# A change to a kernel

A Trainium2 kernel in Tile for eight cores. Each change is traced through the code before it is run; then its result is given, and at the end why.

## The inputs

From the reference program:

~~~python
kernel_name = 'mk_perceiver_d1_seqx_r4_761e1c'
~~~

The reference program's inputs, by name, type and shape, before any split over the cores:

~~~text
x: bfloat16 [2, 256, 256]
ctx_1024: bfloat16 [2, 4096, 256]
L0_xattn_w_q: bfloat16 [256, 256]
L0_xattn_w_kv: bfloat16 [256, 32]
L0_xattn_w_concat: bfloat16 [256, 256]
L0_attn_W_qkv: bfloat16 [256, 3072]
L0_attn_b_qkv: bfloat16 [3072]
L0_attn_W_out: bfloat16 [1024, 256]
L0_attn_b_out: bfloat16 [256]
L0_ffn_gate_w: bfloat16 [16, 256]
L0_ffn_gate_bias: bfloat16 [16]
L0_ffn_Wg: bfloat16 [16, 128, 256]
L0_ffn_Wu: bfloat16 [16, 128, 256]
L0_ffn_Wd: bfloat16 [16, 256, 128]
L0_ffn_Ws_g: bfloat16 [256, 256]
L0_ffn_Ws_u: bfloat16 [256, 256]
L0_ffn_Ws_d: bfloat16 [256, 256]
~~~

## The kernel

This version passes the check below. Parts that the changes do not touch are left out, as marked.

~~~python
import concourse.bass as bass
import concourse.tile as tile
from concourse import mybir
from concourse.masks import make_identity
BF = mybir.dt.bfloat16
F32 = mybir.dt.float32
ACT = mybir.ActivationFunctionType
ALU = mybir.AluOpType
AX = mybir.AxisListType
ET = mybir.EngineType
ALL = [list(range(8))]
R8 = ("core_a", "core_b", "hbm")
R4 = ("core_b", "hbm")
def input_shard_spec():
    return {
        "x": ("core_a", R4, None),
        "ctx_1024": ("core_a", R4, None),
        "L0_ffn_Wg": (R8, None, None),
        "L0_ffn_Wu": (R8, None, None),
        "L0_ffn_Wd": (R8, None, None),
        "L0_ffn_Ws_g": (R8, None),
        "L0_ffn_Ws_u": (R8, None),
        "L0_ffn_Ws_d": (R8, None),
    }
VW = 17
WG, WU, WD, WSG, WSU, WSD, WTOT = 0, 512, 1024, 1536, 1600, 1664, 1728
def kernel(tc, ins, outs):
    nc = tc.nc
    V, S, G, T, SP = nc.vector, nc.scalar, nc.gpsimd, nc.tensor, nc.sync
    mm = T.matmul
# ... lines 31 to 34 left out
        tc.manual_schedule(engines={ET.PE, ET.Activation, ET.DVE, ET.Pool, ET.SP}),
    ):
        tiles = {}
        def tl(shape, dt, name):
            if name not in tiles:
                tiles[name] = cp.tile(shape, dt, name=name)
            return tiles[name]
        def bk(bank, name, dt=F32, n=1):
            return pp.tile([128, (512 if dt == F32 else 1024) * n], dt, offset=2048 * bank, name=name)
# ... lines 44 to 48 left out
        SP.dma_start(out=x_in[:], in_=ins["x"][0])
        S.dma_start(out=ctx[:, 0:2, :], in_=csrc[:, 0:2, :])
        SP.dma_start(out=wkv[:], in_=ins["L0_xattn_w_kv"].rearrange("(c p) n -> p c n", p=128))
        S.dma_start(out=ctx[:, 2:4, :], in_=csrc[:, 2:4, :])
        SP.dma_start(out=wq[:], in_=ins["L0_xattn_w_q"].rearrange("(c p) n -> p c n", p=128))
        SP.dma_start(out=ctx[:, 4:8, :], in_=csrc[:, 4:8, :])
        wnat = tl([128, 3, 2, 256], BF, "wnat")
        wdn = tl([128, 2, 2, 128], BF, "wdn")
        wsn = tl([32, 3, 256], BF, "wsn")
        SP.dma_start(out=wnat[:, 0], in_=ins["L0_ffn_Wg"].rearrange("e i h -> i e h"))
        SP.dma_start(out=wnat[:, 1], in_=ins["L0_ffn_Wu"].rearrange("e i h -> i e h"))
        for e in range(2):
            SP.dma_start(out=wdn[:, e], in_=ins["L0_ffn_Wd"][e].rearrange("(c p) i -> p c i", p=128))
        for n, nm in enumerate(("g", "u", "d")):
            SP.dma_start(out=wsn[:, n], in_=ins["L0_ffn_Ws_" + nm][:, :])
        wqkv = tl([128, 2, 3072], BF, "wqkv")
        wqs = ins["L0_attn_W_qkv"].rearrange("(c p) n -> p c n", p=128)
        wc = tl([128, 2, 256], BF, "wc")
        wout = tl([128, 8, 256], BF, "wout")
        def late_loads():
            SP.dma_start(out=wqkv[:, :, 1024:2048], in_=wqs[:, :, 1024:2048])
            for hf in range(2):
                SP.dma_start(out=wc[64 * hf:64 * hf + 64], in_=ins["L0_xattn_w_concat"][128 * hf:128 * hf + 128].rearrange("(t p) n -> p t n", t=2))
            SP.dma_start(out=wout[:], in_=ins["L0_attn_W_out"].rearrange("(k p) n -> p k n", p=128))
            SP.dma_start(out=wqkv[:, :, 0:1024], in_=wqs[:, :, 0:1024])
            SP.dma_start(out=wqkv[:, :, 2048:3072], in_=wqs[:, :, 2048:3072])
        bq = tl([128, 8], BF, "bq")
        bv = tl([128, 8], BF, "bv")
        bo = tl([1, 256], BF, "bo")
        gw = tl([16, 256], BF, "gw")
        gb = tl([1, 16], BF, "gb")
        bqkv = ins["L0_attn_b_qkv"]
        with nc.allow_non_contiguous_dma(reason="small bias"):
            SP.dma_start(out=bq[:], in_=bqkv[0:1024].rearrange("(k p) -> p k", p=128))
            SP.dma_start(out=bv[:], in_=bqkv[2048:3072].rearrange("(k p) -> p k", p=128))
        SP.dma_start(out=bo[:], in_=ins["L0_attn_b_out"].rearrange("(o n) -> o n", o=1))
        SP.dma_start(out=gw[:], in_=ins["L0_ffn_gate_w"][:, :])
        SP.dma_start(out=gb[:], in_=ins["L0_ffn_gate_bias"].rearrange("(o n) -> o n", o=1))
        zer = tl([128, 512], BF, "zer")
        V.memset(zer[:], 0.0)
        mhalf = tl([128, 64], F32, "mhalf")
# ... lines 90 to 93 left out
        G.memset(mask[:], 1.0)
        G.affine_select(out=mask[:], in_=mask[:], compare_op=ALU.is_ge, fill=0.0, base=0, pattern=[[-16, 4]], channel_multiplier=1)
        G.affine_select(out=mask[:], in_=mask[:], compare_op=ALU.is_ge, fill=0.0, base=15, pattern=[[16, 4]], channel_multiplier=-1)
        pay = tl([128, 1024 + 8 * VW], BF, "pay")
        PA = 256 + 8 * VW
# ... lines 99 to 103 left out
        def kcol(ch):
            return ch * 128 if ch < 2 else PA + (ch - 2) * 128
        pv = pay[:, 256:PA].rearrange("p (c v) -> p c v", v=VW)
        G.memset(pv[:, :, 16:17], 1.0)
        onesm = tl([128, 128], BF, "onesm")
# ... lines 109 to 111 left out
        vs = tl([128, 2, 16, 65], BF, "vs")
# ... lines 113 to 115 left out
        m60 = tl([128, 1], F32, "m60")
# ... lines 117 to 120 left out
        tinys = tl([1, 4, 65], BF, "tinys")
        G.memset(tinys[:], 0.0)
        G.memset(tinys[:, :, 64:65], 1e-37)
        onesb = tl([1, 128], BF, "onesb")
        G.memset(onesb[:], 1.0)
        g8 = tl([64, 8], F32, "g8")
        G.memset(g8[:], -1e30)
        def pe_warm(dst, n):
            for _ in range(n):
                mm(dst, lhsT=zer[:, 0:128], rhs=zer[:, 0:dst.shape[-1]], start=True, stop=True, skip_group_check=True)
        wz = bk(4, "wz")
# ... lines 132 to 134 left out
        V.bn_stats(out=st[:], in_=x_in[:])
        V.bn_aggr(out=mv[:], in_=st[:])
        ve = tl([64, 1], F32, "ve")
        V.tensor_scalar(out=ve[:], in0=mv[:, 1:2], scalar1=1e-5, scalar2=None, op0=ALU.add)
        rs = tl([64, 1], F32, "rs")
        G.tensor_tensor(out=rs[:], in0=ve[:], in1=mhalf[0:64, 0:1], op=ALU.pow)
        xn = tl([64, 256], BF, "xn")
        V.tensor_scalar(out=xn[:], in0=x_in[:], scalar1=mv[:, 0:1], scalar2=rs[:], op0=ALU.subtract, op1=ALU.mult)
        wk8 = tl([128, 2, 4, 16], BF, "wk8")
        V.tensor_copy(wk8[:], wkv[:, :, 0:16].rearrange("p c (o d) -> p c o d", o=1).to_broadcast([128, 2, 4, 16]))
        ctxT = tl([128, 2, 1024], BF, "ctxT")
        def ctx_T(p, eng, bank):
            ps = bk(bank, f"cps{p}", BF)
            for k in range(2):
                for c in range(2):
                    T.transpose(ps[:, (c * 2 + k) * 128:(c * 2 + k + 1) * 128], ctx[:, 2 * p + k, c * 128:(c + 1) * 128], ident[:])
            eng(ctxT[:, :, p * 256:(p + 1) * 256], ps[:, 0:512].rearrange("p (c k) -> p c k", c=2))
        def ctx_K(p, eng, bank):
            ps = bk(bank, f"kps{p}")
            for c in range(2):
                mm(ps[0:64, 0:256], lhsT=wk8[:, c].rearrange("p a b -> p (a b)"), rhs=ctxT[:, c, p * 256:(p + 1) * 256], start=(c == 0), stop=(c == 1))
            eng(pay[0:64, kcol(2 * p):kcol(2 * p) + 256], ps[0:64, 0:256])
        vps_ = [None]
        def ctx_V(p):
            for ch in (2 * p, 2 * p + 1):
                for c in range(2):
                    mm(vps_[0][:, ch * 16:(ch + 1) * 16], lhsT=ctxT[:, c, ch * 128:(ch + 1) * 128], rhs=wkv[:, c, 16:32], start=(ch == 0 and c == 0), stop=(c == 1), skip_group_check=True)
        ctx_T(0, S.copy, 0)
        ctx_T(1, S.copy, 1)
        pe_warm(wz[:, 0:256], 1)
        tps = bk(5, "tps1", BF)
        for c in range(2):
            T.transpose(tps[:, c * 64:(c + 1) * 64], xn[:, c * 128:(c + 1) * 128], ident[0:64, 0:64])
        xnT = tl([128, 2, 64], BF, "xnT")
        V.tensor_copy(xnT[:].rearrange("p c f -> p (c f)"), tps[:, 0:128])
        pe_warm(wz[:, 0:256], 1)
        qps = bk(6, "qps")
        for ht in range(4):
            for c in range(2):
                mm(qps[0:64, ht * 64:(ht + 1) * 64], lhsT=wq[:, c, ht * 64:(ht + 1) * 64], rhs=xnT[:, c, :], start=(c == 0), stop=(c == 1))
        ctx_K(0, S.copy, 7)
        for hf in range(2):
            V.tensor_tensor(
                out=Qbd[0:64, hf],
                in0=qps[0:64, hf * 128:(hf + 1) * 128].rearrange("p (o q) -> p o q", o=1).to_broadcast([64, 4, 128]),
                in1=mask[:].rearrange("p (b o) -> p b o", o=1).to_broadcast([64, 4, 128]), op=ALU.mult,
            )
        ko = [tl([128, PA], BF, f"koa{j}") for j in range(3)], [tl([128, 768], BF, f"kob{j}") for j in range(3)]
# ... lines 183 to 186 left out
        NIT = 32
        def kt(i, n=128):
            s_, ch = order[i]
            return pay[0:n, kcol(ch):kcol(ch) + 128] if s_ == 0 else (ko[0][s_ - 1][0:n, ch * 128:(ch + 1) * 128] if ch < 2 else ko[1][s_ - 1][0:n, (ch - 2) * 128:(ch - 1) * 128])
        def vt(i):
            s_, ch = order[i]
            return pv[:, ch, :] if s_ == 0 else ko[0][s_ - 1][:, 256 + ch * VW:256 + (ch + 1) * VW]
        sps, Pt = {}, {}
        units = [[(0, 0), (1, 0)], [(0, 1), (1, 1)]] + [[(c, 0), (c, 1)] for c in range(2, NIT)]
        def do_S(i):
            if i >= NIT:
                pe_warm(bk(2 * (i % 2), f"wz{i}"), 2)
                return
            sps[i] = bk(2 * (i % 2), f"sps{i}", F32, 2)
            for u, (c, hf) in enumerate(units[i]):
                mm(sps[i][:, u * 512:(u + 1) * 512], lhsT=kt(c), rhs=Qbd[:, hf].rearrange("p a b -> p (a b)"), start=True, stop=True)
        def do_exp(i):
            Pt[i] = wp.tile([128, 1024], BF, name=f"P{i}", tag="P", bufs=4)
            S.activation(Pt[i][:], sps[i][:], ACT.Exp, scale=0.25)
        def ops_floor():
            mm(ops_[0][:, 0:8 * VW], lhsT=onesb[:], rhs=tinyx[:].rearrange("p a b -> p (a b)"), start=True, stop=False, skip_group_check=True)
        def do_PV(i):
            for u, (c, hf) in enumerate(units[i]):
                for rb in range(4):
                    j = hf * 4 + rb
                    mm(
                        ops_[0][:, j * VW:(j + 1) * VW], lhsT=Pt[i][:, (u * 4 + rb) * 128:(u * 4 + rb + 1) * 128], rhs=vt(c),
                        start=False, stop=(i == NIT - 1), skip_group_check=True,
                    )
        ctx_K(1, S.copy, 5)
        do_S(0)
        ctx_T(2, V.tensor_copy, 7)
        do_S(1)
        ctx_T(3, V.tensor_copy, 5)
        vps_[0] = bk(4, "vps_")
        ctx_V(0)
        ctx_V(1)
        ctx_K(2, V.tensor_copy, 6)
        ctx_K(3, V.tensor_copy, 7)
        ctx_V(2)
        ctx_V(3)
        V.tensor_copy(pv[:, :, 0:16], vps_[0][:, 0:128].rearrange("p (k v) -> p k v", v=16))
        ops_[0] = bk(4, "ops")
        tb = [0]
        def pt(name, dt=BF):
            tb[0] ^= 1
            return bk(5 + tb[0], name, dt)
        bg = {}
        def at(i):
            def deco(f):
                bg.setdefault(i, []).append(f)
                return f
            return deco
        every_a = tl([128, 8, PA], BF, "every_a")
        every_b = tl([64, 8, 768], BF, "every_b")
        def gather(dst, src, nm):
            with tc.collective(replica_groups=ALL, shared_outs=[dst], sems=1) as cc:
                n = cc.remote_dma_broadcast_einops(dst, src, remote_sem=cc.sems[0], repeat="R p f -> S p R f")
                cc.wait_inc(cc.sems[0], n, acquire=[dst])
        slots = {}
        @at(0)
        def _():
            with tc.collective(replica_groups=ALL, shared_outs=[every_a[:], every_b[:]], sems=2) as cc:
                n = cc.remote_dma_broadcast_einops(every_a[:], pay[:, 0:PA], remote_sem=cc.sems[0], repeat="R p f -> S p R f")
                m = cc.remote_dma_broadcast_einops(every_b[:], pay[0:64, PA:], remote_sem=cc.sems[1], repeat="R p f -> S p R f")
                G.memset(wqkv[0:1, 0, 1024:1026], 0.0)
                cc.wait_inc(cc.sems[0], n, acquire=[every_a[:]])
                cc.wait_inc(cc.sems[1], m, acquire=[every_b[:]])
            late_loads()
        @at(1)
        def _():
            pid = V.partition_id()
            for j in range(3):
                slots[j] = V.snap((pid // 4) * 4 + (pid + (j + 1)) % 4)
            pids = S.partition_id()
            slots["s"] = S.snap((pids // 4) * 4)
        def take(j, b):
            ev = every_b if b else every_a
            V.tensor_copy((ko[1][j][0:64] if b else ko[0][j][:]).rearrange("p (o f) -> p o f", o=1), ev[:, bass.ds(slots[j], 1), :])
# ... lines 266 to 270 left out
        def wtr(m, off):
            ps = pt(f"wps{m}")
            for e in range(2):
                for c in range(2):
                    k = e * 2 + c
                    T.transpose(ps[:, k * 128:(k + 1) * 128], wnat[:, m, e, c * 128:(c + 1) * 128] if m < 2 else wdn[:, e, c, :], ident[:])
            V.tensor_copy(wt[:, off:off + 512], ps[:, 0:512])
# ... lines 278 to 282 left out
        def _():
            ps = pt("wps3")
            for n in range(3):
                for c in range(2):
                    k = n * 2 + c
                    T.transpose(ps[:, k * 32:(k + 1) * 32], wsn[:, n, c * 128:(c + 1) * 128], ident[0:32, 0:32])
            V.tensor_copy(wt[:, WSG:WSG + 192], ps[:, 0:192])
            gather(wall[:], wt[:], "w")
            for m, off in ((0, WSG), (1, WSU)):
                for c in range(2):
                    G.tensor_copy(wsT[:, m, c, :].rearrange("p (r f) -> p r f", r=8), wall[:, :, off + c * 32:off + c * 32 + 32])
        wkT = tl([128, 8, 256], BF, "wkT")
        def wk_tr(J):
            ps = pt(f"wk{J}")
            for jj in range(2):
                j = J * 2 + jj
                for c in range(2):
                    T.transpose(ps[:, (jj * 2 + c) * 128:(jj * 2 + c + 1) * 128], wqkv[:, c, 1024 + j * 128:1024 + (j + 1) * 128], ident[:])
            V.tensor_scalar(out=wkT[:, 2 * J:2 * J + 2, :].rearrange("p a b -> p (a b)"), in0=ps[:, 0:512], scalar1=0.125, scalar2=None, op0=ALU.mult)
        for J in range(4):
# ... lines 303 to 307 left out
        woutc = tl([128, 8, 256], BF, "woutc")
# ... lines 309 to 312 left out
        def _():
            V.tensor_scalar(out=xc[:], in0=x_in[:], scalar1=mv[:, 0:1], scalar2=None, op0=ALU.subtract)
            V.tensor_copy(xch[:], xc[:])
            V.tensor_tensor(out=xcl[:], in0=xc[:], in1=xch[:], op=ALU.subtract)
# ... lines 317 to 319 left out
        def _():
            V.reduce_sum(out=wmean[:, 0:2], in_=wc[:], axis=AX.X)
            V.tensor_scalar(out=wmean[:, 0:2], in0=wmean[:, 0:2], scalar1=1.0 / 256, scalar2=None, op0=ALU.mult)
            for t in range(2):
                V.tensor_scalar(out=wcc[:, t], in0=wc[:, t], scalar1=wmean[:, t:t + 1], scalar2=None, op0=ALU.subtract)
        def wo_mean(k4):
            V.reduce_sum(out=wmean[:, 2 + k4 * 4:6 + k4 * 4], in_=wout[:, 4 * k4:4 * k4 + 4], axis=AX.X)
            V.tensor_scalar(out=wmean[:, 2 + k4 * 4:6 + k4 * 4], in0=wmean[:, 2 + k4 * 4:6 + k4 * 4], scalar1=1.0 / 256, scalar2=None, op0=ALU.mult)
            for k in range(4 * k4, 4 * k4 + 4):
                V.tensor_scalar(out=woutc[:, k], in0=wout[:, k], scalar1=wmean[:, 2 + k:3 + k], scalar2=None, op0=ALU.subtract)
# ... lines 330 to 332 left out
        gwT = tl([128, 2, 16], F32, "gwT")
        gb5 = tl([64, 16], F32, "gb5")
        ident32 = tl([64, 64], F32, "ident32")
# ... lines 336 to 338 left out
        def _():
            V.reduce_sum(out=bmean[:], in_=bo[:], axis=AX.X)
            V.tensor_scalar(out=bmean[:], in0=bmean[:], scalar1=1.0 / 256, scalar2=None, op0=ALU.mult)
            V.tensor_scalar(out=boc[:], in0=bo[:], scalar1=bmean[:], scalar2=None, op0=ALU.subtract)
            V.tensor_copy(ident32[:], ident[0:64, 0:64])
            V.reduce_sum(out=gm1[:], in_=gw[:], axis=AX.X)
            V.tensor_scalar(out=gm1[:], in0=gm1[:], scalar1=1.0 / 256, scalar2=None, op0=ALU.mult)
            V.tensor_scalar(out=gwc[:], in0=gw[:], scalar1=gm1[:], scalar2=None, op0=ALU.subtract)
        def acc_start():
            acc[0] = bk(7, "acc")
            a = acc[0]
            for c in range(2):
                mm(a[:, c * 64:(c + 1) * 64], lhsT=xch[:, c * 128:(c + 1) * 128], rhs=ident[0:64, 0:64], start=(c == 0), stop=False, skip_group_check=True)
            for c in range(2):
                mm(a[:, c * 64:(c + 1) * 64], lhsT=xcl[:, c * 128:(c + 1) * 128], rhs=ident[0:64, 0:64], start=False, stop=False, skip_group_check=True)
            mm(a[0:64, 128:384], lhsT=ident[0:64, 0:64], rhs=x_in[:], start=False, stop=False, skip_group_check=True)
        def const_c(ks):
            for k in ks:
                for c in range(2):
                    mm(acc[0][:, c * 64:(c + 1) * 64], lhsT=woutc[:, k, c * 128:(c + 1) * 128], rhs=bv[:, k:k + 1].to_broadcast([128, 64]), start=False, stop=False, skip_group_check=True)
        def const_r(ks):
            for k in ks:
                mm(acc[0][:, 128:384], lhsT=bv[:, k:k + 1].to_broadcast([128, 128]), rhs=wout[:, k, :], start=False, stop=False, skip_group_check=True)
        @at(14)
        def _():
            ps = pt("gwp", F32)
            for c in range(2):
                T.transpose(ps[:, c * 16:(c + 1) * 16], gwc[:, c * 128:(c + 1) * 128], ident32[0:16, 0:16])
            mm(ps[0:64, 32:48], lhsT=ones1[:], rhs=gb[:], start=True, stop=True, skip_group_check=True)
            V.tensor_scalar(out=gwT[:].rearrange("p a b -> p (a b)"), in0=ps[:, 0:32], scalar1=0.5, scalar2=None, op0=ALU.mult)
            V.scalar_tensor_tensor(out=gb5[:], in0=idx[:], scalar=-2.0 ** -22, in1=ps[0:64, 32:48], op0=ALU.mult, op1=ALU.add)
            V.tensor_scalar(out=gb5[:], in0=gb5[:], scalar1=0.5, scalar2=None, op0=ALU.add)
        x1ps_ = [None]
        def x1_start():
            x1ps_[0] = bk(5, "x1ps")
            for c in range(2):
                mm(x1ps_[0][:, c * 64:(c + 1) * 64], lhsT=xch[:, c * 128:(c + 1) * 128], rhs=ident[0:64, 0:64], start=(c == 0), stop=False, skip_group_check=True)
        epsr = tl([1, 64], F32, "epsr")
        one_f = tl([1, 64], F32, "one_f")
        G.memset(epsr[:], 256e-5)
        G.memset(one_f[:], 1.0)
        for i in range(NIT):
            do_exp(i)
            do_S(i + 2)
            if i == 1:
                ops_floor()
                do_PV(0)
            if i >= 1:
                do_PV(i)
            for f in bg.get(i, ()):
                f()
        x3 = tl([64, 256], BF, "x3")
        okall = tl([128, 8, 16], BF, "okall")
        flag = tl([128, 1], mybir.dt.int32, "flag")
        negones = tl([8, 128], BF, "negones")
        G.memset(negones[:], -1.0)
        def true_max(ssb, Ps):
            id32 = tl([128, 128], F32, "id32")
            V.tensor_copy(id32[:], ident[:])
# ... lines 398 to 409 left out
        def slow_cross():
# ... lines 411 to 432 left out
            for i in range(NIT):
# ... lines 434 to 438 left out
                P = wp.tile([128, 1024], BF, name=f"PS{i}", tag="P", bufs=4)
# ... lines 440 to 442 left out
        def warm(n):
            for _ in range(n):
                mm(acc[0][:, 384:512], lhsT=zer[:, 0:128], rhs=zer[:, 0:128], start=False, stop=False, skip_group_check=True)
        def tail(slow):
# ... lines 447 to 468 left out
            gather(ev2[:], x1T[:].rearrange("p a b -> p (a b)"), "x1")
            const_c((0, 1, 2, 3))
            vps = bk(6, "vps")
            mm(vps[0:64, 0:64], lhsT=one_f[:], rhs=epsr[:], start=True, stop=False)
            for c in range(2):
                mm(vps[0:64, 0:64], lhsT=x1T[:, c, :], rhs=x1T[:, c, :], start=False, stop=(c == 1))
            veb = tl([64, 1], F32, "veb")
            gsc = tl([64, 64], F32, "gsc")
            V.scalar_tensor_tensor(out=gsc[:], in0=vps[0:64, 0:64], scalar=1.0 / 256, in1=ident32[:], op0=ALU.mult, op1=ALU.mult, accum_out=veb[:])
            rq = tl([64, 1], F32, "rq")
            G.tensor_tensor(out=rq[:], in0=veb[:], in1=mhalf[0:64, 0:1], op=ALU.pow)
            q2 = bk(4, "q2")
            for j in range(8):
                for c in range(2):
                    mm(q2[:, j * 64:(j + 1) * 64], lhsT=wqkv[:, c, j * 128:(j + 1) * 128], rhs=x1T[:, c, :], start=(c == 0), stop=(c == 1))
            q2s = tl([128, 512], F32, "q2s")
            S.copy(q2s[:], q2[:])
            rBp = bk(5, "rBp")
            mm(rBp[:, 0:64], lhsT=rq[:].to_broadcast([64, 128]), rhs=ident32[:], start=True, stop=True)
            const_c((4, 5, 6, 7))
            for c in range(2):
                for t in range(2):
                    mm(a[:, c * 64:(c + 1) * 64], lhsT=wcc[:, t, c * 128:(c + 1) * 128], rhs=oT[:, t * 64:(t + 1) * 64], start=False, stop=False, skip_group_check=True)
            const_r(range(8))
            xT = tl([128, 2, 4, 64], BF, "xT")
            S.copy(xT[:].rearrange("p c r f -> p r c f"), ev2[:, bass.ds(slots["s"], 4), :].rearrange("p r (c f) -> p r c f", c=2))
            QS = tl([128, 8, 64], BF, "QS")
            QR = tl([128, 8, 64], BF, "QR")
            for hf in range(2):
                sl = slice(4 * hf, 4 * hf + 4)
                V.tensor_tensor(out=QR[:, sl], in0=q2s[:, hf * 256:(hf + 1) * 256].rearrange("p (j q) -> p j q", j=4), in1=rBp[:, 0:64].rearrange("p (o q) -> p o q", o=1).to_broadcast([128, 4, 64]), op=ALU.mult)
            for hf in range(2):
                sl = slice(4 * hf, 4 * hf + 4)
                V.tensor_tensor(out=QS[:, sl], in0=QR[:, sl], in1=bqx[:, sl], op=ALU.add)
            def xk(c, kc_):
                return xT[:, c, 2 * kc_:2 * kc_ + 2, :].rearrange("p r f -> p (r f)")
            sqk = tl([128, 2, 4, 64], BF, "sqk")
            V.tensor_tensor(out=sqk[:], in0=xT[:], in1=xT[:], op=ALU.mult)
            def v_mm(kc_, half, bank):
                vp = bk(bank, f"v{kc_}{half}")
                for c in range(2):
                    mm(vp[:], lhsT=xk(c, kc_), rhs=wqkv[:, c, 2048 + half * 512:2048 + (half + 1) * 512], start=(c == 0), stop=(c == 1))
                return vp
            def v_out(vp, kc_, half, act):
                o, i_ = vs[:, kc_, half * 8:(half + 1) * 8, 0:64], vp[:].rearrange("p (h d) -> p h d", d=64)
                if act:
                    S.activation(o, i_, ACT.Copy, scale=rk[:, kc_:kc_ + 1])
                else:
                    V.tensor_scalar(out=o, in0=i_, scalar1=rk[:, kc_:kc_ + 1], scalar2=None, op0=ALU.mult)
            vp00 = v_mm(0, 0, 6)
            vp01 = v_mm(0, 1, 4)
            gps = [[bk(0, "g00"), bk(1, "g01")], [bk(2, "g10"), bk(3, "g11")]]
            Gs = tl([128, 2, 1024], BF, "Gs")
            def g_mm(c):
                for j in range(8):
                    for hp in range(2):
                        mm(
                            gps[c][hp][:, j * 64:(j + 1) * 64],
                            lhsT=wkT[64 * hp:64 * hp + 64, j, c * 128:(c + 1) * 128],
                            rhs=QS[64 * hp:64 * hp + 64, j, :], start=True, stop=True, skip_group_check=True,
                        )
            g_mm(0)
            vkp = bk(5, "vkp")
            for kc_ in range(2):
                for c in range(2):
                    mm(vkp[:, kc_:kc_ + 1], lhsT=sqk[:, c, 2 * kc_:2 * kc_ + 2, :].rearrange("p r f -> p (r f)"), rhs=onesm[:, 0:1], start=(c == 0), stop=(c == 1), skip_group_check=True)
            g_mm(1)
            vk = tl([128, 2], F32, "vk")
            rk = tl([128, 2], F32, "rk")
            S.copy(Gs[:, 0, 0:512], gps[0][0][:])
            V.tensor_copy(Gs[:, 0, 512:1024], gps[0][1][:])
            V.tensor_scalar(out=vk[:], in0=vkp[:, 0:2], scalar1=1e-5, scalar2=None, op0=ALU.add)
            G.tensor_tensor(out=rk[:], in0=vk[:], in1=mhalf[:, 0:2], op=ALU.pow)
            S.copy(Gs[:, 1, 0:512], gps[1][0][:])
            V.tensor_copy(Gs[:, 1, 512:1024], gps[1][1][:])
            Ps = tl([128, 2, 1024], BF, "Ps")
            ssb = tl([128, 2, 1024], F32, "ssb") if slow else None
            s2 = [bk(0, "s20", F32, 2), bk(2, "s21", F32, 2)]
            def s_mm(kc_):
                for c in range(2):
                    for half in range(2):
                        mm(s2[kc_][:, half * 512:(half + 1) * 512], lhsT=xk(c, kc_), rhs=Gs[:, c, half * 512:(half + 1) * 512], start=(c == 0), stop=(c == 1))
            def s_out(kc_):
                if slow:
                    S.activation(ssb[:, kc_, :], s2[kc_][:], ACT.Copy, scale=rk[:, kc_:kc_ + 1])
                else:
                    S.activation(Ps[:, kc_, :], s2[kc_][:], ACT.Exp, scale=rk[:, kc_:kc_ + 1], bias=m60[:])
            s_mm(0)
            v_out(vp00, 0, 0, True)
            v_out(vp01, 0, 1, False)
            s_out(0)
            s_mm(1)
            vp10 = v_mm(1, 0, 5)
            vp11 = v_mm(1, 1, 6)
            s_out(1)
            v_out(vp10, 1, 0, False)
            v_out(vp11, 1, 1, False)
            if slow:
                true_max(ssb, Ps)
            for t in range(2):
                mm(a[0:64, 128:384], lhsT=oT[:, t * 64:(t + 1) * 64], rhs=wc[:, t, :], start=False, stop=False, skip_group_check=True)
            mm(a[0:64, 128:384], lhsT=ones1[:], rhs=bo[:], start=False, stop=False, skip_group_check=True)
            dsl = tl([1, 1], F32, "dsl")
            S.activation(dsl[:], g8[0:1, 0:1], ACT.Silu)
            o2 = tl([128, 8, 64], BF, "o2")
            rd2 = rdall[:, 8:16].rearrange("p (a j) o -> p a j o", a=2)
            o2T = tl([128, 4, 128], BF, "o2T")
            opt = [bk(0, "op0"), bk(1, "op1")]
            for aa in range(2):
                mm(opt[aa][:, 0:260], lhsT=onesb[:], rhs=tinys[:].rearrange("p a b -> p (a b)"), start=True, stop=False, skip_group_check=True)
                opv = opt[aa][:, 0:260].rearrange("p (j v) -> p j v", v=65)
                for jj in range(4 * aa, 4 * aa + 4):
                    col = (jj % 4) * 65
                    for par in range(2):
                        h = par * 8 + jj
                        pc = (h % 2) * 512 + (h // 2) * 64
                        for kc_ in range(2):
                            mm(opt[aa][64 * par:64 * par + 64, col:col + 65], lhsT=Ps[:, kc_, pc:pc + 64], rhs=vs[:, kc_, h, :], start=False, stop=(kc_ == 1), skip_group_check=True)
                V.reciprocal(rd2[:, aa], opv[:, :, 64:65])
                V.tensor_tensor(out=o2[:, 4 * aa:4 * aa + 4, :], in0=opv[:, :, 0:64], in1=rd2[:, aa].to_broadcast([128, 4, 64]), op=ALU.mult)
            for aa in range(2):
                ps = bk(2 + aa, f"o2t{aa}", BF)
                for J in range(2 * aa, 2 * aa + 2):
                    T.transpose(ps[:, (J % 2) * 128:(J % 2 + 1) * 128], o2[:, 2 * J:2 * J + 2, :].rearrange("p a b -> p (a b)"), ident[:])
                if aa == 0:
                    V.tensor_copy(o2T[:, 2 * aa:2 * aa + 2, :].rearrange("p a b -> p (a b)"), ps[:, 0:256])
                else:
                    S.copy(o2T[:, 2 * aa:2 * aa + 2, :].rearrange("p a b -> p (a b)"), ps[:, 0:256])
            for aa in range(2):
                for J in range(2 * aa, 2 * aa + 2):
                    for par in range(2):
                        for c in range(2):
                            mm(a[:, c * 64:(c + 1) * 64], lhsT=woutc[:, par * 4 + J, c * 128:(c + 1) * 128], rhs=o2T[:, J, par * 64:(par + 1) * 64], start=False, stop=(J == 3 and par == 1), skip_group_check=True)
            x2f = tl([128, 2, 64], F32, "x2f")
            x2b = tl([128, 2, 64], BF, "x2b")
            S.copy(x2b[:].rearrange("p a b -> p (a b)"), a[:, 0:128])
            V.tensor_copy(x2f[:].rearrange("p a b -> p (a b)"), a[:, 0:128])
            lg = bk(2, "lg")
            var = bk(6, "var")
            mm(var[0:64, 0:64], lhsT=one_f[:], rhs=epsr[:], start=True, stop=False)
            for c in range(2):
                mm(var[0:64, 0:64], lhsT=x2b[:, c, :], rhs=x2b[:, c, :], start=False, stop=(c == 1))
            for c in range(2):
                mm(lg[0:64, 0:16], lhsT=x2f[:, c, :], rhs=gwT[:, c, :], start=(c == 0), stop=(c == 1))
            ve2 = tl([64, 1], F32, "ve2")
            V.scalar_tensor_tensor(out=gsc[:], in0=var[0:64, 0:64], scalar=1.0 / 256, in1=ident32[:], op0=ALU.mult, op1=ALU.mult, accum_out=ve2[:])
            r2 = tl([64, 1], F32, "r2")
            G.tensor_tensor(out=r2[:], in0=ve2[:], in1=mhalf[0:64, 0:1], op=ALU.pow)
            if not slow:
                ok1 = tl([128, 16], F32, "ok1")
                ok2 = tl([128, 16], F32, "ok2")
                okb = tl([128, 16], BF, "okb")
                rf = rdall[:].rearrange("p a b -> p (a b)")
                G.tensor_scalar(out=ok1[:], in0=rf, scalar1=1e-34, scalar2=None, op0=ALU.is_ge)
                G.tensor_scalar(out=ok2[:], in0=rf, scalar1=1e29, scalar2=None, op0=ALU.is_le)
                G.tensor_tensor(out=okb[:], in0=ok1[:], in1=ok2[:], op=ALU.mult)
                gather(okall[:], okb[:], "ok")
            th = tl([64, 16], F32, "th")
            S.activation(th[:], lg[0:64, 0:16], ACT.Tanh, scale=r2[:])
            r2B = bk(3, "r2B")
            mm(r2B[:, 0:64], lhsT=r2[:].to_broadcast([64, 128]), rhs=ident32[:], start=True, stop=True)
            x2T = tl([128, 2, 64], BF, "x2T")
            V.tensor_tensor(out=x2T[:], in0=x2f[:], in1=r2B[:, 0:64].rearrange("p (o q) -> p o q", o=1).to_broadcast([128, 2, 64]), op=ALU.mult)
            sfc = tl([64, 16], F32, "sfc")
            V.scalar_tensor_tensor(out=sfc[:], in0=th[:], scalar=0.5, in1=gb5[:], op0=ALU.mult, op1=ALU.add)
            s4 = sfc[:].rearrange("p (g e) -> p g e", e=4)
            pr = tl([64, 4, 6], F32, "pr")
            V.tensor_tensor(out=pr[:, :, 0:2], in0=s4[:, :, 0:2], in1=s4[:, :, 2:4], op=ALU.add)
            V.tensor_tensor(out=pr[:, :, 2:5], in0=s4[:, :, 0:3], in1=s4[:, :, 1:4], op=ALU.add)
            V.tensor_tensor(out=pr[:, :, 5:6], in0=s4[:, :, 0:1], in1=s4[:, :, 3:4], op=ALU.add)
            sc = tl([64, 16], F32, "sc")
            V.tensor_scalar(out=sc[:], in0=th[:], scalar1=0.5, scalar2=0.5, op0=ALU.mult, op1=ALU.add)
            V.tensor_reduce(out=g8[:, 0:4], in_=pr[:], op=ALU.max, axis=AX.X)
            gm = tl([64, 8], F32, "gm")
            V.max(out=gm[:], in_=g8[:])
            pen = tl([64, 4], F32, "pen")
            V.tensor_scalar(out=pen[:], in0=g8[:, 0:4], scalar1=gm[:, 1:2], scalar2=-1e30, op0=ALU.is_lt, op1=ALU.mult)
            msk = tl([64, 16], F32, "msk")
            V.tensor_tensor(out=msk[:].rearrange("p (g e) -> p g e", e=4), in0=s4, in1=pen[:].rearrange("p (g o) -> p g o", o=1).to_broadcast([64, 4, 4]), op=ALU.add)
# ... lines 648 to 663 left out
            def proj(e):
                for m, off in ((0, WG), (1, WU)):
                    if e < 16:
                        dst = (gq, uq)[m][e // 8][:, (e % 8) * 64:(e % 8 + 1) * 64]
                    else:
                        dst = shp[:, m * 128 + (e - 16) * 64:m * 128 + (e - 15) * 64]
                    for c in range(2):
                        o = off + (e % 2) * 256 + c * 128
                        lt = wall[:, e // 2, o:o + 128] if e < 16 else wsT[:, m, c, (e - 16) * 128:(e - 15) * 128]
                        mm(dst, lhsT=lt, rhs=x2T[:, c, :], start=(c == 0), stop=(c == 1))
            ORD = (0, 2, 1, 3)
            for q4 in ORD:
                for e in range(4 * q4, 4 * q4 + 4):
                    proj(e)
                cs = slice(q4 * 256, (q4 + 1) * 256)
                ls = slice((q4 % 2) * 256, (q4 % 2 + 1) * 256)
                S.activation(sg[:, cs], gq[q4 // 2][:, ls], ACT.Silu)
                S.copy(uu[:, cs], uq[q4 // 2][:, ls])
            proj(16)
            proj(17)
            S.activation(sg[:, 1024:1152], shp[:, 0:128], ACT.Silu)
            S.copy(uu[:, 1024:1152], shp[:, 128:256])
            G.tensor_tensor(out=hh[:, 1024:1152], in0=sg[:, 1024:1152], in1=uu[:, 1024:1152], op=ALU.mult)
            for J in range(4):
                for par in range(2):
                    mm(a[0:64, 128:384], lhsT=o2T[:, J, par * 64:(par + 1) * 64], rhs=wout[:, par * 4 + J, :], start=False, stop=(J == 3 and par == 1), skip_group_check=True)
            cwp = [bk(2, "cwp0"), bk(3, "cwp1")]
            for e in range(16):
                mm(cwp[e // 8][:, (e % 8) * 64:(e % 8 + 1) * 64], lhsT=cwb[:, e:e + 1].to_broadcast([64, 128]), rhs=ident[0:64, 0:64], start=True, stop=True)
            x2 = tl([64, 256], F32, "x2")
            xsum = tl([64, 1], F32, "xsum")
            S.activation(x2[:], a[0:64, 128:384], ACT.Copy, accum_out=xsum[:])
            r2p = tl([64, 1], F32, "r2p")
            G.tensor_scalar(out=r2p[:], in0=r2[:], scalar1=1.0, scalar2=None, op0=ALU.add)
            mr = tl([64, 1], F32, "mr")
            G.tensor_scalar(out=mr[:], in0=xsum[:], scalar1=-1.0 / 256, scalar2=r2[:], op0=ALU.mult, op1=ALU.mult)
            x2s = tl([64, 256], F32, "x2s")
            G.tensor_scalar(out=x2s[:], in0=x2[:], scalar1=r2p[:], scalar2=mr[:], op0=ALU.mult, op1=ALU.add)
            yp = bk(6, "yp")
            k = 0
            def down(e):
                nonlocal k
                if e < 16:
                    rt = wall[:, e // 2, WD + (e % 2) * 256:WD + (e % 2) * 256 + 256]
                else:
                    rt = wall[:, :, WSD + (e - 16) * 32:WSD + (e - 16) * 32 + 32]
                mm(yp[0:64, 0:256], lhsT=hh[:, e * 64:(e + 1) * 64], rhs=rt, start=(k == 0), stop=(k == 17))
                k += 1
            if not slow:
                okp = bk(7, "okp")
                mm(okp[:, 0:128], lhsT=onesm[:], rhs=okall[:].rearrange("p a b -> p (a b)"), start=True, stop=True)
            down(16)
            down(17)
            for q4 in ORD:
                cs = slice(q4 * 256, (q4 + 1) * 256)
                V.tensor_tensor(out=gu[:, cs], in0=sg[:, cs], in1=uu[:, cs], op=ALU.mult)
            for q4 in ORD:
                cs = slice(q4 * 256, (q4 + 1) * 256)
                V.tensor_tensor(out=hh[:, cs], in0=gu[:, cs], in1=cwp[q4 // 2][:, (q4 % 2) * 256:(q4 % 2 + 1) * 256], op=ALU.mult)
                for e in range(4 * q4, 4 * q4 + 4):
                    down(e)
            if not slow:
                okm = tl([128, 1], F32, "okm")
                V.tensor_reduce(out=okm[:], in_=okp[:, 0:128], op=ALU.min, axis=AX.X)
                V.tensor_scalar(out=flag[:], in0=okm[:], scalar1=0.499, scalar2=None, op0=ALU.is_lt)
                bad = nc.values_load(flag[0:1, 0:1], engines=(ET.PE, ET.Activation, ET.DVE, ET.Pool), min_val=0, max_val=1, skip_runtime_bounds_check_because="a comparison result, 0 or 1")
            V.tensor_tensor(out=x3[:], in0=yp[0:64, 0:256], in1=x2s[:], op=ALU.add)
            return None if slow else bad
        bad = tail(False)
        with tc.If(bad != 0, preferred_fallthrough_block=False):
            slow_cross()
            tail(True)
        fin = tl([64, 8, 256], BF, "fin")
        gather(fin[:], x3[:], "fin")
        SP.dma_start(out=outs[0].rearrange("b (r p) f -> p (b r) f", p=64), in_=fin[:])
~~~

## The check

Each version is built for the chip and then run in the instruction-level simulator with its race detector on. The run must end, and the outputs must be finite and agree with the reference within bounds. A version can fail by a data race, a semaphore race, a deadlock, NaN or inf, wrong values, a read of memory that it has not written, or a refusal by the build. The simulator fills memory that was never written with NaN and refuses most reads of bytes that still belong to an earlier tile. Tile gives a tile its slot at its first write; tiles of one tag take their slots in the order in which the code first writes them, while other ready work may be reordered; a deadlock over slots is found when the kernel is built. The race detector takes semaphore waits and drains, with what follows from them, as order. Queue order serves between TensorE's matmuls and transposes, except in the row-tile case below; on another engine it does not order a compute instruction's write after an earlier compute instruction's read, whatever the distance. It also counts as data races, when nothing orders them, two engines on one PSUM bank and 32-partition quadrant, reads included; two matmuls from different row tiles of one tiling mode into one bank and quadrant; and two Pool instructions in which different Q7 cores both read or both write the same 16 partitions, the cores being counted from each operand's start partition. A wait on an engine's compute instruction covers its earlier compute instructions. Most reads of SBUF or PSUM bytes last written under another tensor's name are refused, padding included.

## Change 1, to the kernel above

~~~diff
--- before.py
+++ after.py
@@ -160,8 +160,8 @@
                 for c in range(2):
                     mm(vps_[0][:, ch * 16:(ch + 1) * 16], lhsT=ctxT[:, c, ch * 128:(ch + 1) * 128], rhs=wkv[:, c, 16:32], start=(ch == 0 and c == 0), stop=(c == 1), skip_group_check=True)
         ctx_T(0, S.copy, 0)
+        pe_warm(wz[:, 0:256], 1)
         ctx_T(1, S.copy, 1)
-        pe_warm(wz[:, 0:256], 1)
         tps = bk(5, "tps1", BF)
         for c in range(2):
             T.transpose(tps[:, c * 64:(c + 1) * 64], xn[:, c * 128:(c + 1) * 128], ident[0:64, 0:64])
@@ -195,7 +195,7 @@
         units = [[(0, 0), (1, 0)], [(0, 1), (1, 1)]] + [[(c, 0), (c, 1)] for c in range(2, NIT)]
         def do_S(i):
             if i >= NIT:
-                pe_warm(bk(2 * (i % 2), f"wz{i}"), 2)
+                pe_warm(bk(6, f"wz{i}"), 2)
                 return
             sps[i] = bk(2 * (i % 2), f"sps{i}", F32, 2)
             for u, (c, hf) in enumerate(units[i]):
@@ -221,6 +221,8 @@
         vps_[0] = bk(4, "vps_")
         ctx_V(0)
         ctx_V(1)
+        do_exp(0)
+        do_S(2)
         ctx_K(2, V.tensor_copy, 6)
         ctx_K(3, V.tensor_copy, 7)
         ctx_V(2)
@@ -378,8 +380,9 @@
         G.memset(epsr[:], 256e-5)
         G.memset(one_f[:], 1.0)
         for i in range(NIT):
-            do_exp(i)
-            do_S(i + 2)
+            if i:
+                do_exp(i)
+                do_S(i + 2)
             if i == 1:
                 ops_floor()
                 do_PV(0)
@@ -483,13 +486,13 @@
                     mm(q2[:, j * 64:(j + 1) * 64], lhsT=wqkv[:, c, j * 128:(j + 1) * 128], rhs=x1T[:, c, :], start=(c == 0), stop=(c == 1))
             q2s = tl([128, 512], F32, "q2s")
             S.copy(q2s[:], q2[:])
+            const_c((4, 5, 6, 7))
             rBp = bk(5, "rBp")
             mm(rBp[:, 0:64], lhsT=rq[:].to_broadcast([64, 128]), rhs=ident32[:], start=True, stop=True)
-            const_c((4, 5, 6, 7))
             for c in range(2):
                 for t in range(2):
                     mm(a[:, c * 64:(c + 1) * 64], lhsT=wcc[:, t, c * 128:(c + 1) * 128], rhs=oT[:, t * 64:(t + 1) * 64], start=False, stop=False, skip_group_check=True)
-            const_r(range(8))
+            const_r((0, 1, 2))
             xT = tl([128, 2, 4, 64], BF, "xT")
             S.copy(xT[:].rearrange("p c r f -> p r c f"), ev2[:, bass.ds(slots["s"], 4), :].rearrange("p r (c f) -> p r c f", c=2))
             QS = tl([128, 8, 64], BF, "QS")
@@ -520,13 +523,16 @@
             gps = [[bk(0, "g00"), bk(1, "g01")], [bk(2, "g10"), bk(3, "g11")]]
             Gs = tl([128, 2, 1024], BF, "Gs")
             def g_mm(c):
-                for j in range(8):
-                    for hp in range(2):
-                        mm(
-                            gps[c][hp][:, j * 64:(j + 1) * 64],
-                            lhsT=wkT[64 * hp:64 * hp + 64, j, c * 128:(c + 1) * 128],
-                            rhs=QS[64 * hp:64 * hp + 64, j, :], start=True, stop=True, skip_group_check=True,
-                        )
+                for i4, j0 in enumerate((0, 1, 4, 5)):
+                    for k in range(2):
+                        for gr in range(2):
+                            j, hp = j0 + 2 * gr, k ^ gr
+                            col = (2 * i4 + hp) * 64
+                            mm(
+                                gps[c][gr][:, col:col + 64],
+                                lhsT=wkT[64 * hp:64 * hp + 64, j, c * 128:(c + 1) * 128],
+                                rhs=QS[64 * hp:64 * hp + 64, j, :], start=True, stop=True, skip_group_check=True,
+                            )
             g_mm(0)
             vkp = bk(5, "vkp")
             for kc_ in range(2):
@@ -548,11 +554,12 @@
                 for c in range(2):
                     for half in range(2):
                         mm(s2[kc_][:, half * 512:(half + 1) * 512], lhsT=xk(c, kc_), rhs=Gs[:, c, half * 512:(half + 1) * 512], start=(c == 0), stop=(c == 1))
-            def s_out(kc_):
+            def s_out(kc_, cs=slice(0, 1024)):
                 if slow:
-                    S.activation(ssb[:, kc_, :], s2[kc_][:], ACT.Copy, scale=rk[:, kc_:kc_ + 1])
+                    S.activation(ssb[:, kc_, cs], s2[kc_][:, cs], ACT.Copy, scale=rk[:, kc_:kc_ + 1])
                 else:
-                    S.activation(Ps[:, kc_, :], s2[kc_][:], ACT.Exp, scale=rk[:, kc_:kc_ + 1], bias=m60[:])
+                    S.activation(Ps[:, kc_, cs], s2[kc_][:, cs], ACT.Exp, scale=rk[:, kc_:kc_ + 1], bias=m60[:])
+            const_r((3, 4, 5, 6, 7))
             s_mm(0)
             v_out(vp00, 0, 0, True)
             v_out(vp01, 0, 1, False)
@@ -560,7 +567,8 @@
             s_mm(1)
             vp10 = v_mm(1, 0, 5)
             vp11 = v_mm(1, 1, 6)
-            s_out(1)
+            s_out(1, slice(0, 512))
+            s_out(1, slice(512, 1024))
             v_out(vp10, 1, 0, False)
             v_out(vp11, 1, 1, False)
             if slow:
@@ -574,46 +582,35 @@
             rd2 = rdall[:, 8:16].rearrange("p (a j) o -> p a j o", a=2)
             o2T = tl([128, 4, 128], BF, "o2T")
             opt = [bk(0, "op0"), bk(1, "op1")]
-            for aa in range(2):
-                mm(opt[aa][:, 0:260], lhsT=onesb[:], rhs=tinys[:].rearrange("p a b -> p (a b)"), start=True, stop=False, skip_group_check=True)
+            def pv2(aa, kc_):
+                for jj in range(4):
+                    for par in range(2):
+                        col = jj * 65
+                        pc = aa * 512 + (par * 4 + jj) * 64
+                        mm(opt[aa][64 * par:64 * par + 64, col:col + 65], lhsT=Ps[:, kc_, pc:pc + 64], rhs=vs[:, kc_, par * 8 + 4 * aa + jj, :], start=False, stop=(kc_ == 1), skip_group_check=True)
+            def o2_out(aa):
                 opv = opt[aa][:, 0:260].rearrange("p (j v) -> p j v", v=65)
-                for jj in range(4 * aa, 4 * aa + 4):
-                    col = (jj % 4) * 65
-                    for par in range(2):
-                        h = par * 8 + jj
-                        pc = (h % 2) * 512 + (h // 2) * 64
-                        for kc_ in range(2):
-                            mm(opt[aa][64 * par:64 * par + 64, col:col + 65], lhsT=Ps[:, kc_, pc:pc + 64], rhs=vs[:, kc_, h, :], start=False, stop=(kc_ == 1), skip_group_check=True)
                 V.reciprocal(rd2[:, aa], opv[:, :, 64:65])
                 V.tensor_tensor(out=o2[:, 4 * aa:4 * aa + 4, :], in0=opv[:, :, 0:64], in1=rd2[:, aa].to_broadcast([128, 4, 64]), op=ALU.mult)
-            for aa in range(2):
+            def o2_T(aa, eng):
                 ps = bk(2 + aa, f"o2t{aa}", BF)
                 for J in range(2 * aa, 2 * aa + 2):
                     T.transpose(ps[:, (J % 2) * 128:(J % 2 + 1) * 128], o2[:, 2 * J:2 * J + 2, :].rearrange("p a b -> p (a b)"), ident[:])
-                if aa == 0:
-                    V.tensor_copy(o2T[:, 2 * aa:2 * aa + 2, :].rearrange("p a b -> p (a b)"), ps[:, 0:256])
-                else:
-                    S.copy(o2T[:, 2 * aa:2 * aa + 2, :].rearrange("p a b -> p (a b)"), ps[:, 0:256])
-            for aa in range(2):
+                eng(o2T[:, 2 * aa:2 * aa + 2, :].rearrange("p a b -> p (a b)"), ps[:, 0:256])
+            def o2_proj(aa):
                 for J in range(2 * aa, 2 * aa + 2):
                     for par in range(2):
                         for c in range(2):
                             mm(a[:, c * 64:(c + 1) * 64], lhsT=woutc[:, par * 4 + J, c * 128:(c + 1) * 128], rhs=o2T[:, J, par * 64:(par + 1) * 64], start=False, stop=(J == 3 and par == 1), skip_group_check=True)
-            x2f = tl([128, 2, 64], F32, "x2f")
-            x2b = tl([128, 2, 64], BF, "x2b")
-            S.copy(x2b[:].rearrange("p a b -> p (a b)"), a[:, 0:128])
-            V.tensor_copy(x2f[:].rearrange("p a b -> p (a b)"), a[:, 0:128])
-            lg = bk(2, "lg")
-            var = bk(6, "var")
-            mm(var[0:64, 0:64], lhsT=one_f[:], rhs=epsr[:], start=True, stop=False)
-            for c in range(2):
-                mm(var[0:64, 0:64], lhsT=x2b[:, c, :], rhs=x2b[:, c, :], start=False, stop=(c == 1))
-            for c in range(2):
-                mm(lg[0:64, 0:16], lhsT=x2f[:, c, :], rhs=gwT[:, c, :], start=(c == 0), stop=(c == 1))
-            ve2 = tl([64, 1], F32, "ve2")
-            V.scalar_tensor_tensor(out=gsc[:], in0=var[0:64, 0:64], scalar=1.0 / 256, in1=ident32[:], op0=ALU.mult, op1=ALU.mult, accum_out=ve2[:])
-            r2 = tl([64, 1], F32, "r2")
-            G.tensor_tensor(out=r2[:], in0=ve2[:], in1=mhalf[0:64, 0:1], op=ALU.pow)
+            for aa in range(2):
+                mm(opt[aa][:, 0:260], lhsT=onesb[:], rhs=tinys[:].rearrange("p a b -> p (a b)"), start=True, stop=False, skip_group_check=True)
+                pv2(aa, 0)
+            pv2(0, 1)
+            o2_out(0)
+            pv2(1, 1)
+            o2_T(0, V.tensor_copy)
+            o2_out(1)
+            o2_proj(0)
             if not slow:
                 ok1 = tl([128, 16], F32, "ok1")
                 ok2 = tl([128, 16], F32, "ok2")
@@ -623,10 +620,33 @@
                 G.tensor_scalar(out=ok2[:], in0=rf, scalar1=1e29, scalar2=None, op0=ALU.is_le)
                 G.tensor_tensor(out=okb[:], in0=ok1[:], in1=ok2[:], op=ALU.mult)
                 gather(okall[:], okb[:], "ok")
+            o2_T(1, S.copy)
+            o2_proj(1)
+            x2f = tl([128, 2, 64], F32, "x2f")
+            x2b = tl([128, 2, 64], BF, "x2b")
+            S.copy(x2b[:].rearrange("p a b -> p (a b)"), a[:, 0:128])
+            V.tensor_copy(x2f[:].rearrange("p a b -> p (a b)"), a[:, 0:128])
+            lg = bk(2, "lg")
+            var = bk(6, "var")
+            mm(var[0:64, 0:64], lhsT=one_f[:], rhs=epsr[:], start=True, stop=False)
+            for c in range(2):
+                mm(var[0:64, 0:64], lhsT=x2b[:, c, :], rhs=x2b[:, c, :], start=False, stop=(c == 1))
+            for c in range(2):
+                mm(lg[0:64, 0:16], lhsT=x2f[:, c, :], rhs=gwT[:, c, :], start=(c == 0), stop=(c == 1))
+            def rows(Js):
+                for J in Js:
+                    for par in range(2):
+                        mm(a[0:64, 128:384], lhsT=o2T[:, J, par * 64:(par + 1) * 64], rhs=wout[:, par * 4 + J, :], start=False, stop=(J == 3 and par == 1), skip_group_check=True)
+            rows((0, 1))
+            ve2 = tl([64, 1], F32, "ve2")
+            V.scalar_tensor_tensor(out=gsc[:], in0=var[0:64, 0:64], scalar=1.0 / 256, in1=ident32[:], op0=ALU.mult, op1=ALU.mult, accum_out=ve2[:])
+            r2 = tl([64, 1], F32, "r2")
+            G.tensor_tensor(out=r2[:], in0=ve2[:], in1=mhalf[0:64, 0:1], op=ALU.pow)
             th = tl([64, 16], F32, "th")
             S.activation(th[:], lg[0:64, 0:16], ACT.Tanh, scale=r2[:])
             r2B = bk(3, "r2B")
             mm(r2B[:, 0:64], lhsT=r2[:].to_broadcast([64, 128]), rhs=ident32[:], start=True, stop=True)
+            rows((2, 3))
             x2T = tl([128, 2, 64], BF, "x2T")
             V.tensor_tensor(out=x2T[:], in0=x2f[:], in1=r2B[:, 0:64].rearrange("p (o q) -> p o q", o=1).to_broadcast([128, 2, 64]), op=ALU.mult)
             sfc = tl([64, 16], F32, "sfc")
@@ -684,9 +704,8 @@
             S.activation(sg[:, 1024:1152], shp[:, 0:128], ACT.Silu)
             S.copy(uu[:, 1024:1152], shp[:, 128:256])
             G.tensor_tensor(out=hh[:, 1024:1152], in0=sg[:, 1024:1152], in1=uu[:, 1024:1152], op=ALU.mult)
-            for J in range(4):
-                for par in range(2):
-                    mm(a[0:64, 128:384], lhsT=o2T[:, J, par * 64:(par + 1) * 64], rhs=wout[:, par * 4 + J, :], start=False, stop=(J == 3 and par == 1), skip_group_check=True)
+            if not slow:
+                mm(a[:, 384:512], lhsT=onesm[:], rhs=okall[:].rearrange("p a b -> p (a b)"), start=False, stop=True, skip_group_check=True)
             cwp = [bk(2, "cwp0"), bk(3, "cwp1")]
             for e in range(16):
                 mm(cwp[e // 8][:, (e % 8) * 64:(e % 8 + 1) * 64], lhsT=cwb[:, e:e + 1].to_broadcast([64, 128]), rhs=ident[0:64, 0:64], start=True, stop=True)
@@ -709,24 +728,21 @@
                     rt = wall[:, :, WSD + (e - 16) * 32:WSD + (e - 16) * 32 + 32]
                 mm(yp[0:64, 0:256], lhsT=hh[:, e * 64:(e + 1) * 64], rhs=rt, start=(k == 0), stop=(k == 17))
                 k += 1
-            if not slow:
-                okp = bk(7, "okp")
-                mm(okp[:, 0:128], lhsT=onesm[:], rhs=okall[:].rearrange("p a b -> p (a b)"), start=True, stop=True)
             down(16)
             down(17)
             for q4 in ORD:
                 cs = slice(q4 * 256, (q4 + 1) * 256)
                 V.tensor_tensor(out=gu[:, cs], in0=sg[:, cs], in1=uu[:, cs], op=ALU.mult)
+            if not slow:
+                okm = tl([128, 1], F32, "okm")
+                V.tensor_reduce(out=okm[:], in_=a[:, 384:512], op=ALU.min, axis=AX.X)
+                V.tensor_scalar(out=flag[:], in0=okm[:], scalar1=0.499, scalar2=None, op0=ALU.is_lt)
+                bad = nc.values_load(flag[0:1, 0:1], engines=(ET.PE, ET.Activation, ET.DVE, ET.Pool), min_val=0, max_val=1, skip_runtime_bounds_check_because="a comparison result, 0 or 1")
             for q4 in ORD:
                 cs = slice(q4 * 256, (q4 + 1) * 256)
                 V.tensor_tensor(out=hh[:, cs], in0=gu[:, cs], in1=cwp[q4 // 2][:, (q4 % 2) * 256:(q4 % 2 + 1) * 256], op=ALU.mult)
                 for e in range(4 * q4, 4 * q4 + 4):
                     down(e)
-            if not slow:
-                okm = tl([128, 1], F32, "okm")
-                V.tensor_reduce(out=okm[:], in_=okp[:, 0:128], op=ALU.min, axis=AX.X)
-                V.tensor_scalar(out=flag[:], in0=okm[:], scalar1=0.499, scalar2=None, op0=ALU.is_lt)
-                bad = nc.values_load(flag[0:1, 0:1], engines=(ET.PE, ET.Activation, ET.DVE, ET.Pool), min_val=0, max_val=1, skip_runtime_bounds_check_because="a comparison result, 0 or 1")
             V.tensor_tensor(out=x3[:], in0=yp[0:64, 0:256], in1=x2s[:], op=ALU.add)
             return None if slow else bad
         bad = tail(False)
~~~

### Trace

1. The hunks in diff order:
 - `pe_warm(wz[:, 0:256], 1)` moves between the two `ctx_T` calls (bank 4).
 - The idle warm-up in `do_S` moves from bank 0 or 2 to bank 6.
 - `do_exp(0)` and `do_S(2)` move ahead of the loop (banks 0 to 3, tag "P").
 - `const_c((4, 5, 6, 7))` moves ahead of `rBp`, and `const_r` is split 3 + 5 (bank 7).
 - `g_mm` gets a new order, new banks and new columns (banks 0 to 3).
 - `s_out` takes a column slice.
 - The PV, `o2`, transpose and projection loops become functions (banks 0 to 3, 7), with new Ps columns.
 - The "ok" gather, the `rows` matmuls and the variance steps are reordered.
 - `okp` becomes `a[:, 384:512]` (bank 7), and `values_load` moves before the last products.

2. Warm-ups. `wz` is `bk(4, "wz")`. The moved call writes it from zeroed `zer`, and nothing printed reads it between its two places. For i = 32 and 33 the target is `bk(6, ...)`, called in loop trips 30 and 31. Bank 6 is shared with `pt`, which alternates 5 and 6. These are fresh tiles over used addresses, so Tile must order them after the accessors of the older tile. `vps = bk(6, "vps")` comes later and begins with `start=True`. The printed lines show no reader of the warm-up values.

3. Early exp. Does `do_S(2)` read keys before they exist? `units[2]` is `[(2, 0), (2, 1)]`, so it reads `kt(2)`, and `order` is in lines left out. If `order[2]` is a local chunk 0 to 3, its columns come from `ctx_K(0)` or `ctx_K(1)`, both issued earlier. `do_exp(0)` reads `sps[0]`, written by `do_S(0)`, and `do_S(2)` then reuses banks 0 and 1 after that read. The loop skips both for i = 0, so nothing is emitted twice. P slots: P0, P1 and later are still first written in rising order with four bufs, and `do_PV(0)` comes at i = 1, so in the written order at most two are live before release. The `order` list decides the rest and is not shown.

4. `const_c` and `const_r`. All are `start=False` accumulations into `acc[0]`. The indices 0-2 and 3-7 cover range(8) once. Both parts precede the reads of `a`. Only their place in TensorE's order shifts.

5. `g_mm`, head layout first. Heads are h = 2j + hp. For gr = 0, j runs 0, 1, 4, 5, giving heads 0, 1, 2, 3, 8, 9, 10, 11 at columns (2·i4 + hp)·64, slots 0 to 7. The reader uses `pc = aa * 512 + (par * 4 + jj) * 64` for head `par * 8 + 4 * aa + jj`. With aa = 0, head 3 gives slot 3 and head 8 gives slot 4, which match. With aa = 1 the heads are 4-7 and 12-15; gr = 1 gives j = 2, 3, 6, 7, the same heads in the same slots. Values in the printed path agree.

6. `g_mm`, banks. The operands are `wkT[64 * hp:64 * hp + 64, ...]` and `QS[64 * hp:64 * hp + 64, j, :]`: K = 64, starting at partition 0 or 64. These are two row tiles of one 64-row tiling. The output is `gps[c][gr][:, col:col + 64]`, 128 partitions, all four quadrants. First trip of `g_mm(0)`, i4 = 0:
 - k = 0, gr = 0: j = 0, hp = 0, bank 0, column 0.
 - k = 0, gr = 1: j = 2, hp = 1, bank 1, column 64.
 - k = 1, gr = 0: j = 0, hp = 1, bank 0, column 64.
 - k = 1, gr = 1: j = 2, hp = 0, bank 1, column 0.
Before the change the bank index was `hp`, so each bank had one row tile only. Now bank 0 receives row tile 0 and then row tile 64, and bank 1 the reverse.

7. Does anything order the first and third matmuls of step 6? They write disjoint columns, but the rule is by bank and quadrant. The alternation puts consecutive matmuls in different banks: the third shares row tile 64 with the second, and the fourth shares row tile 0 with the first. So same-row-tile order gives 1 before 4 and 2 before 3. It gives no edge from 1 to 3. The Trainium skill's TensorE page says matmuls start and end in program order, which spaces the pair in time but does not make 1 finish before 3 begins; its PSUM page says that different row tiles may not access one bank at the same time and that software must synchronize them. No semaphore wait separates them: both operands, `wkT` and `QS`, are ready before the first matmul, and Tile gives two TensorE instructions that write one tile queue order only. The check states that queue order does not serve across row tiles.

8. Middle trip: i4 = 2, j0 = 4 has bank 0 written at column 256 from row tile 0 and at 320 from row tile 64. Last trip: i4 = 3, gr = 1, j = 7 has bank 1 written at 448 from row tile 64, then at 384 from row tile 0. `g_mm(1)` repeats this on banks 2 and 3. Thus the conflict is in every trip, and the fast `tail(False)` runs it unconditionally.

9. Split `s_out`. Slices 0:512 and 512:1024 of `s2[1]` cover the former range; both precede `pv2(_, 1)` in the code. Each bank is written before it is read.

10. PV and `o2`. Each `opt[aa]` starts with the K = 1 `tinys` matmul over all 128 partitions, then kc_ = 0 and kc_ = 1 accumulate. The `par` halves are column tiles in disjoint quadrants with K = 128, thus no second row tile. `o2_out(0)` reads bank 0 while `pv2(1, 1)` writes bank 1. `o2_T` uses banks 2 and 3 after the `s2[1]` reads. `o2_proj(0)` follows `o2_T(0)`.

11. "ok" gather. `rf` reads all of `rdall`; `rd2[:, 1]` is written in `o2_out(1)`, emitted before it. Pool later reaches `r2` behind the gather's wait; every core issues its send before that wait, so no cycle shows.

12. `a[:, 384:512]`. `acc_start` has one `start=True`, clearing the whole bank's bits. `warm` may add zeros there; otherwise the first write overwrites. Either way the result equals the old `okp`. `V.tensor_reduce` on bank 7 meets `S.activation(x2[:], a[0:64, 128:384], ...)` on the same bank: two engines, reads both, but in one tensor, where Tile orders same-bank pairs. The early `values_load` needs only that reduce, and PE's `down` follows it.

13. Ranking. The row-tile conflict in `g_mm` is the fault, met on the normal path, certain from the code and closed by no wait. Remaining doubt is whether the alternating order gives the detector an edge from matmul 1 to 3; the stated rules supply none. The forecast is a data race in PSUM banks 0 and 1.

Verdict before the run: it fails with a data race (chance of passing: 13 in 100).

### Result

The version failed with a data race.

~~~text
concourse.bass_interp.WorkerRaceCondition: Worker process crashed during simulation: 1 (exit code 1), 2 (exit code 1), 3 (exit code 1), 4 (exit code 1), 5 (exit code 1), 6 (exit code 1), 8 (exit code 1)
Worker 1 raised bass_rust.PsumBankConflict: PSUM bank conflict (core 0): PE WRITE(g00_950) and the earlier PE WRITE(g00_950) both use PSUM bank 0, partitions 0-31, and nothing orders them: the earlier instruction is PE instruction #960 and engine PE is only synchronized with PE instructions through #936. PSUM collision: two Tensor Engine matmuls from different row tiles (stationary operands at SBUF partitions 0 and 64, tiling mode 64x128) write the same PSUM bank quadrant (partitions 0-127 and 0-127) without ordering. The PE array runs different row tiles of one tiling mode concurrently; on tr [cut]
Prior Instruction I-955 :  PE Matmult wait:S[DVE_88]>=69 out=[dt.float32@g00_950_set:[[512, 128], [1, 64]]] in=[dt.bfloat16@QS_936_set:[[512, 64], [1, 64]], dt.bfloat16@wkT_299_set:[[2048, 64], [1, 128]]] start_tensor_calc=True stop_tensor_calc=True tile_size=(64, 128) tile_position=(0, 0) ldweights=False  layer=timed_kernel
Current Instruction I-957 :  PE Matmult out=[dt.float32@g00_950_set+64:[[512, 128], [1, 64]]] in=[dt.bfloat16@QS_936_set+32768:[[512, 64], [1, 64]], dt.bfloat16@wkT_299_set+131072:[[2048, 64], [1, 128]]] start_tensor_calc=True stop_tensor_calc=True tile_size=(64, 128) tile_position=(64, 0) ldweights=False  layer=timed_kernel
Prior Instruction Traceback:
File "kernel.py", line 748, in kernel
bad = tail(False)
File "kernel.py", line 536, in tail
g_mm(0)
File "kernel.py", line 531, in g_mm
mm(
~~~

## Trying a fix

Steps 6 and 7 found this: I-955 and I-957 write g00_950, bank 0, from tile positions (0, 0) and (64, 0). The new `gps[c][gr]` did it. Indexing by `hp` again separates the row tiles; the copies into `Gs` must then supply the new head order.

~~~diff
--- before.py
+++ after.py
@@ -524,14 +524,13 @@
             Gs = tl([128, 2, 1024], BF, "Gs")
             def g_mm(c):
-                for i4, j0 in enumerate((0, 1, 4, 5)):
-                    for k in range(2):
-                        for gr in range(2):
-                            j, hp = j0 + 2 * gr, k ^ gr
-                            col = (2 * i4 + hp) * 64
-                            mm(
-                                gps[c][gr][:, col:col + 64],
-                                lhsT=wkT[64 * hp:64 * hp + 64, j, c * 128:(c + 1) * 128],
-                                rhs=QS[64 * hp:64 * hp + 64, j, :], start=True, stop=True, skip_group_check=True,
-                            )
+                for s_, j in enumerate((0, 1, 4, 5, 2, 3, 6, 7)):
+                    for hp in range(2):
+                        mm(
+                            gps[c][hp][:, s_ * 64:(s_ + 1) * 64],
+                            lhsT=wkT[64 * hp:64 * hp + 64, j, c * 128:(c + 1) * 128],
+                            rhs=QS[64 * hp:64 * hp + 64, j, :], start=True, stop=True, skip_group_check=True,
+                        )
+            def g_out(c, hp, eng):
+                eng(Gs[:, c].rearrange("p (s h f) -> p s h f", h=2, f=64)[:, :, hp, :], gps[c][hp][:].rearrange("p (s f) -> p s f", f=64))
             g_mm(0)
             vkp = bk(5, "vkp")
@@ -542,10 +541,10 @@
             vk = tl([128, 2], F32, "vk")
             rk = tl([128, 2], F32, "rk")
-            S.copy(Gs[:, 0, 0:512], gps[0][0][:])
-            V.tensor_copy(Gs[:, 0, 512:1024], gps[0][1][:])
+            g_out(0, 0, S.copy)
+            g_out(0, 1, V.tensor_copy)
             V.tensor_scalar(out=vk[:], in0=vkp[:, 0:2], scalar1=1e-5, scalar2=None, op0=ALU.add)
             G.tensor_tensor(out=rk[:], in0=vk[:], in1=mhalf[:, 0:2], op=ALU.pow)
-            S.copy(Gs[:, 1, 0:512], gps[1][0][:])
-            V.tensor_copy(Gs[:, 1, 512:1024], gps[1][1][:])
+            g_out(1, 0, S.copy)
+            g_out(1, 1, V.tensor_copy)
             Ps = tl([128, 2, 1024], BF, "Ps")
             ssb = tl([128, 2, 1024], F32, "ssb") if slow else None
~~~

Each of banks 0 to 3 now receives one row tile only. Slot s_ of bank hp goes to column s_ * 128 + hp * 64 of `Gs`, so heads 0-3 and 8-11 fill the first half, as `pv2` expects. The strided destination of the copies is new, but is a plain three-dimensional pattern. The larger risk is a later fault that the first one hid, in the reordered tail or its left-out lines. Chance of passing: 82 in 100.

The patched version passed the check.

The run confirms that one row tile per bank in `g_mm` cures the fault, and that the permuting copies keep the values right; the patched version was not run on a chip. Nothing printed shows whether the run took `tail(True)`, which also goes through the left-out lines of `true_max`. The head grouping and the split `s_out` stay. Given up is an overlap: each half of `Gs` now needs both engines' copies. The old Ps columns in `pv2` would also serve, but there `pv2(0, 1)` would need both slices of `s_out(1)`.

## Why change 1 failed

The deciding rule is in the Trainium skill's PSUM page and in the message: different row tiles may not be in one bank and quadrant together, and software must order them. Before the change the bank index `hp` kept them apart.

A run on a chip would end in error if the two overlap: the PSUM page measured error 1004 at 4 or more fp32 columns, and each matmul here has 64. This exact sequence was not run on a chip.

The trace in hindsight. Steps 6 and 7 decided it, and the message settles the doubt left in step 13: the alternation gives the detector no order between matmuls 1 and 3.

Step 1 is false in "(banks 0 to 3, tag "P")": `do_exp(0)` reads `sps[0]` and `do_S(2)` writes `sps[2]`, both in banks 0 and 1, as step 3 has it.

Step 11 is false: "Pool later reaches `r2` behind the gather's wait". `cc.wait_inc` here only declares a count and holds no engine; later accesses of `okall` wait for it, but the `r2` instruction does not touch `okall`, so Pool goes on to `r2`.

Step 12 is false in "needs only that reduce, and PE's `down` follows it". The load reads `flag`, written by the `tensor_scalar` after the reduce, and `down(16)` and `down(17)` precede the load; 16 of the 18 calls follow it.

Step 3 rested on the left-out `order`. The trace named no second fault, and the patched version showed none.

To carry over. When matmuls of different row tiles (here K = 64 at SBUF partitions 0 and 64) are regrouped, list the row tile, PSUM bank and quadrants of each. Two row tiles of one tiling mode in one bank and quadrant need an order between them that a semaphore wait or a drain gives, even with disjoint columns and another matmul in between.
